# A change to a kernel

A Trainium2 kernel in raw Bass. Each change is traced through the code before it is run; then its result is given, and at the end why.

## The inputs

From the reference program:

~~~python
kernel_name = 'mk_xattn_seq_d4_seqx_r8_e338f8'
~~~

The reference program's inputs, by name, type and shape:

~~~text
x: float32 [64, 128, 128]
ctx_1024: float32 [64, 77, 128]
mask_1xS2_bf0: bool [1, 77]
mask_BxSxS2_ik1: int32 [64, 128, 77]
L0_xattn_ln1_g: float32 [128]
L0_xattn_ln1_b: float32 [128]
L0_xattn_sa_wq: float32 [128, 128]
L0_xattn_sa_bq: float32 [128]
L0_xattn_sa_wk: float32 [128, 128]
L0_xattn_sa_bk: float32 [128]
L0_xattn_sa_wv: float32 [128, 128]
L0_xattn_sa_bv: float32 [128]
L0_xattn_sa_wo: float32 [128, 128]
L0_xattn_sa_bo: float32 [128]
L0_xattn_ln2_g: float32 [128]
L0_xattn_ln2_b: float32 [128]
L0_xattn_ca_wq: float32 [128, 128]
L0_xattn_ca_bq: float32 [128]
L0_xattn_ca_wk: float32 [128, 128]
L0_xattn_ca_bk: float32 [128]
L0_xattn_ca_wv: float32 [128, 128]
L0_xattn_ca_bv: float32 [128]
L0_xattn_ca_wo: float32 [128, 128]
L0_xattn_ca_bo: float32 [128]
L0_xattn_ln3_g: float32 [128]
L0_xattn_ln3_b: float32 [128]
L0_xattn_fc1_w: float32 [128, 512]
L0_xattn_fc1_b: float32 [512]
L0_xattn_fc2_w: float32 [512, 128]
L0_xattn_fc2_b: float32 [128]
L1_xattn_sa_ln_g: float32 [128]
L1_xattn_sa_ln_b: float32 [128]
L1_xattn_sa_in_w: float32 [384, 128]
L1_xattn_sa_in_b: float32 [384]
L1_xattn_sa_out_w: float32 [128, 128]
L1_xattn_sa_out_b: float32 [128]
L1_xattn_ca_q_ln_g: float32 [128]
L1_xattn_ca_q_ln_b: float32 [128]
L1_xattn_ca_kv_ln_g: float32 [128]
L1_xattn_ca_kv_ln_b: float32 [128]
L1_xattn_ca_in_w: float32 [384, 128]
L1_xattn_ca_in_b: float32 [384]
L1_xattn_ca_out_w: float32 [128, 128]
L1_xattn_ca_out_b: float32 [128]
L1_xattn_moe_ln_g: float32 [128]
L1_xattn_moe_ln_b: float32 [128]
L1_xattn_router_w: float32 [8, 128]
L1_xattn_router_b: float32 [8]
L1_xattn_e_fc1_w: float32 [8, 512, 128]
L1_xattn_e_fc1_b: float32 [8, 512]
L1_xattn_e_fc2_w: float32 [8, 128, 512]
L1_xattn_e_fc2_b: float32 [8, 128]
L2_xattn_m_norm_w: float32 [128]
L2_xattn_in_proj_w: float32 [128, 772]
L2_xattn_conv_w: float32 [512, 4]
L2_xattn_conv_b: float32 [512]
L2_xattn_dt_bias: float32 [4]
L2_xattn_A_log: float32 [4]
L2_xattn_D_skip: float32 [4]
L2_xattn_gnorm_w: float32 [256]
L2_xattn_out_proj_w: float32 [256, 128]
L2_xattn_ca_ln_w: float32 [128]
L2_xattn_ca_ln_b: float32 [128]
L2_xattn_Wq: float32 [128, 128]
L2_xattn_Wk: float32 [128, 128]
L2_xattn_Wv: float32 [128, 128]
L2_xattn_Wo: float32 [128, 128]
L3_xattn_Wq: float32 [128, 128]
L3_xattn_bq: float32 [128]
L3_xattn_Wk: float32 [128, 128]
L3_xattn_bk: float32 [128]
L3_xattn_Wv: float32 [128, 128]
L3_xattn_bv: float32 [128]
L3_xattn_Wo: float32 [128, 128]
L3_xattn_bo: float32 [128]
L3_xattn_ln_g: float32 [128]
L3_xattn_ln_b: float32 [128]
~~~

## The kernel

This version passes the check below. Parts that the changes do not touch are left out, as marked.

~~~python
from contextlib import ExitStack
import numpy as np
import concourse.bass as bass
from concourse import mybir
F32 = mybir.dt.float32
BF16 = mybir.dt.bfloat16
I32 = mybir.dt.int32
U8 = mybir.dt.uint8
ALU = mybir.AluOpType
ACT = mybir.ActivationFunctionType
AX = mybir.AxisListType
B, L, LC, D = 64, 128, 77, 128
FF = 512
NE = 8
DI, DS, HM, HP = 256, 128, 4, 64
S, NB = 2, 4
# ... lines 17 to 22 left out
BIG = -(2.0 ** 60)
class Attention:
    def __init__(self, name, heads, keys, wq, wk, wv, wo, bq=None, bk=None, bv=None, bo=None,
                 rope=False, mask=None, norm=None, kv_norm=None):
        self.name, self.heads, self.keys = name, heads, keys
        self.wq, self.wk, self.wv, self.wo = wq, wk, wv, wo
        self.bq, self.bk, self.bv, self.bo = bq, bk, bv, bo
        self.rope, self.mask, self.norm, self.kv_norm = rope, mask, norm, kv_norm
# ... lines 31 to 37 stand in the diff
    Attention("L0s", 16, L, "L0_sa_wq", "L0_sa_wk", "L0_sa_wv", "L0_sa_wo", "L0_sa_bq", "L0_sa_bk", "L0_sa_bv",
              "L0_sa_bo", rope=True, mask="causal", norm=0),
# ... lines 40 to 46 left out
    Attention("L3c", 16, LC, "L3_wq", "L3_wk", "L3_wv", "L3_wo", "L3_bq", "L3_bk", "L3_bv", "L3_bo",
              mask="pairs", norm=9),
]
NORMS = {0: ("L0_ln1_g", "L0_ln1_b"), 1: ("L0_ln2_g", "L0_ln2_b"), 2: ("L0_ln3_g", "L0_ln3_b"),
# ... lines 51 to 88 left out
def attention_steps(a, s):
    t = ATT[a]
    keys, values = [(t.project, a, s, "k")], [("values", a, s)]
    queries = norm_steps(t.norm, s) + [(t.project, a, s, "q")]
    if t.own:
        out = norm_steps(t.norm, s) + keys + [(t.project, a, s, "q")] + values
    else:
# ... lines 96 to 113 stand in the diff
    out += attention_steps(2, s) + attention_steps(3, s)
    out += norm_steps(6, s) + [("route", s), ("gates", s), ("expert_bias", s)]
# ... lines 116 to 120 left out
    out += norm_steps(7, s) + [("step_size", s), ("step_size2", s)]
# ... lines 122 to 129 left out
P, V, A, G, Y = "TensorE", "VectorE", "ScalarE", "GpSimd", "SyncE"
PARTS = {
# ... lines 132 to 142 stand in the diff
    "up": [(P, 0.86), (A, 0.6)], "down": [(P, 3.5), (V, 1.2)],
    "step_size": [(P, 0.1), (V, 0.5), (A, 0.3)], "step_size2": [(V, 2.9)],
    "z": [(P, 0.85), (A, 0.6)], "conv": [(P, 0.85), (V, 3.0), (A, 0.6)], "rows": [(P, 0.43), (V, 1.6)],
    "pairs": [(P, 0.9), (V, 0.7)], "decay_in": [(G, 1.1)], "decay": [(P, 0.85), (A, 0.6)], "weigh": [(G, 1.2)],
# ... lines 147 to 153 stand in the diff
def parts(step):
# ... lines 155 to 161 stand in the diff
    return PARTS[name]
BY_STREAM = ("load", "final", "bias_mlp", "hidden", "mlp", "route", "gates", "expert_bias", "up", "down", "step_size",
# ... lines 164 to 166 left out
    return step[1] if step[0] in BY_STREAM else step[2]
SHARED = [(lambda s: ("hidden", s, 0), lambda s: ("mlp", s)), (lambda s: ("route", s), lambda s: ("gates", s)),
# ... lines 169 to 179 stand in the diff
            out = [(None, ("norm", t.norm, s), None)]
        elif t.kv_norm is not None:
            out = [(None, ("norm", t.kv_norm, s), None)]
# ... lines 183 to 191 stand in the diff
    if kind == "bias_mlp":
# ... lines 193 to 198 left out
        return [(None, ("out", 2, args[1]), None)]
# ... lines 200 to 222 stand in the diff
    if kind == "hidden":
# ... lines 224 to 233 left out
    if kind in ("z", "conv", "step_size"):
# ... lines 235 to 261 left out
def timetable(streams):
# ... lines 263 to 266 left out
    begins, ends, banks = {}, {}, {}
# ... lines 268 to 270 left out
    def place(n, commit):
        step = streams[n][at[n]]
# ... lines 273 to 278 left out
        for option in options:
            floor = 0.0
            while True:
                t, found = floor, []
                for number, (engine, length) in enumerate(length_of):
                    t = max([t, latest.get((n, engine), 0.0)]
                            + [ends[other, theirs or parts(other)[-1][0]] + HOP for mine, other, theirs in waits
# ... lines 286 to 303 left out
                lo, hi = found[k][1], found[k + 1][2] + HOP
# ... lines 305 to 336 left out
        for step in steps:
# ... lines 338 to 355 left out
def plans():
    whole, one = pass_steps(0), pass_steps(1)
    cut = one.index(CUT)
# ... lines 359 to 366 stand in the diff
    return BANKS.get(step[0]) or (ANY if step[0] in WITH_PSUM else None)
class Plan:
    def __init__(self, streams):
        self.begins, self.banks = timetable(streams)
# ... lines 371 to 379 left out
        self.before, last = {}, {}
        for step in self.order[P]:
# ... lines 382 to 390 left out
    def slot(self, step, depth):
        return self.same(step).index(step) % depth
# ... lines 393 to 395 left out
    def earlier(self, step, depth):
        same = self.same(step)
        n = same.index(step) - depth
        return same[n] if n >= 0 else None
def build(nc, x, ctx_rows, ctx_cols, mask_pairs, mask_keys, weights, cols, rows, expert_b2, consts, consts16, out):
    stack = ExitStack()
    with stack:
        def sb(name, shape, dt=F32):
            return stack.enter_context(nc.sbuf_tensor(name, shape, dt))
        sems = {}
        here = [None, None]
        class Signal:
            def __init__(self, name, kind, engine):
                self.sem = stack.enter_context(nc.semaphore(name))
                self.kind, self.engine = kind, engine
                sems[name] = self.sem
            def __call__(self, *other):
                pl, step = here
                other = (self.kind, *other)
                return self.sem, pl.ordinal[self.engine, other] if pl.precedes(other, step) else 0
# ... lines 416 to 420 left out
        b2_sb = sb("b2_sb", [NE, D])
# ... lines 422 to 427 stand in the diff
        def C(name, j=0):
# ... lines 429 to 433 left out
        def K(name):
            o, n = K_AT[name]
            return k_sb[:, o:o + n]
        ident = K("ident")
        ident16 = k16[:, 0:128]
        causal16 = k16[:, 128:256]
# ... lines 440 to 442 left out
        qT = [sb(f"qT{s}", [128, NB * L]) for s in range(S)]
        kT = [sb(f"kT{s}", [128, NB * L]) for s in range(S)]
# ... lines 445 to 462 stand in the diff
        lg = sb("lg", [128, NB, NE])
# ... lines 464 to 468 left out
        gates = [sb(f"gates{s}", [128, NB, NE]) for s in range(S)]
# ... lines 470 to 474 left out
        dt_p = sb("dt_p", [128, NB * HM])
# ... lines 476 to 486 stand in the diff
        loads = [stack.enter_context(nc.semaphore(f"loads{s}")) for s in range(S)]
        preset_link = stack.enter_context(nc.semaphore("preset_link"))
        preset = stack.enter_context(nc.semaphore("preset"))
        fetched = stack.enter_context(nc.semaphore("fetched"))
        fetched_rest = stack.enter_context(nc.semaphore("fetched_rest"))
        stores = [stack.enter_context(nc.semaphore(f"stores{s}")) for s in range(S)]
# ... lines 493 to 498 left out
        sems.update(dve_link=dve_link, pool_link=pool_link)
        mask_ready = Signal("mask_ready", "load", V)
        variance = Signal("variance", "stats", V)
        rstd_ready = Signal("rstd_ready", "stats", G)
        normed = Signal("normed", "norm", V)
# ... lines 504 to 508 left out
        proj_ready = Signal("proj_ready", "project", A)
        rope_made = Signal("rope_made", "rope", P)
        rope_ready = Signal("rope_ready", "rope", V)
        values_made = Signal("values_made", "values", P)
        values_ready = Signal("values_ready", "values", V)
# ... lines 514 to 523 stand in the diff
        heads_ready = Signal("heads_ready", "regroup", V)
# ... lines 525 to 568 left out
        gate_turned = Signal("gate_turned", "turn_gate", P)
# ... lines 570 to 576 stand in the diff
                    "step_size": dt_abs, "z": z_ready, "conv": conv_done, "rows": rows_scaled,
                    "pairs": pairs_ready, "decay": decay_exp, "scan": scan_added, "turn_gate": uT_ready,
                    "mamba_out": mamba_added}
        def bank(pl, step, n=0):
            return ps[:, pl.banks[step][n], :]
        def of_attention(a):
            return ATT[a], ATT[a].keys
# ... lines 584 to 597 left out
        def tell(eng, ins, signal, *own):
            assert (signal.kind, *own) == here[1]
            ins.then_inc(signal.sem, 1)
            eng.wait_ge(*signal(*own))
        def turn_begin(eng, it, share):
# ... lines 603 to 605 left out
            for sem in list(sems.values())[share::5]:
# ... lines 607 to 618 left out
        def _(sp):
            def load(s, it):
                g = it * (S * NB) + s * NB
# ... lines 622 to 628 stand in the diff
            sp.dma_start(r_sb[:], rows.broadcast_to([128, R_N])).then_inc(fetched, 16)
            load(0, 0)
# ... lines 631 to 636 stand in the diff
                    sp.sem_inc(cleared, 1)
                    sp.sem_inc(go, 1)
                    for s in range(S):
                        sp.sem_clear(loads[s])
                    if ("load", 0) in pl.place:
                        load(0, it)
                    for sem in list(sems.values())[4::5]:
                        sp.sem_clear(sem)
                    sp.wait_ge(arrived, it * 8)
                    sp.sem_inc(cleared, 1)
                    sp.sem_inc(go, 1)
                for step in pl.order[Y]:
                    now(pl, step)
                    kind, s = step
                    if kind == "load" and s:
                        sp.wait_ge(*final_normed(s))
                        load(s, it)
                        if pl is FIRST:
                            sp.dma_start(w_sb[:, W_L1:W_N], weights[:, W_L1:W_N]).then_inc(fetched_rest, 16)
                    elif kind == "store":
                        sp.wait_ge(*out_rows(s))
                        g = it * (S * NB) - s * NB
                        sp.dma_start(out[bass.ds(g, NB)].rearrange("b q d -> q b d"), xh[s][:]).then_inc(stores[s], 16)
            all_turns(sp, turn)
            for s in range(S):
# ... lines 662 to 668 stand in the diff
            def turn(pl, it):
                if pl is not FIRST:
                    turn_begin(pe, it, 0)
                for step in pl.order[P]:
                    now(pl, step)
                    kind, args = step[0], step[1:]
                    for old in pl.before[step]:
                        released = RELEASED[old[0]]
                        pe.wait_ge(released.sem, pl.ordinal[released.engine, old])
                    p = bank(pl, step)
                    if kind == "norm":
# ... lines 680 to 683 left out
                        else:
                            pe.wait_ge(*normed(n, s))
# ... lines 686 to 689 left out
                    elif kind in ("project", "rope"):
# ... lines 691 to 698 left out
                        if what == "q" or t.own or t.kv_norm is not None:
                            pe.wait_ge(*hT_ready(t.norm if what == "q" or t.own else t.kv_norm, s))
# ... lines 701 to 706 left out
                        i.then_inc((rope_made if t.rope else projected).sem, 1)
# ... lines 708 to 714 left out
                        i.then_inc(values_made.sem, 1)
# ... lines 716 to 762 stand in the diff
                    elif kind == "turn_out":
                        a, s = args
                        pe.wait_ge(*heads_ready(a, s, NB - 1))
# ... lines 766 to 849 left out
                    elif kind == "decay":
                        s, b = args
                        pe.wait_ge(*decay_in(s, b))
                        mm(p, K("after"), m1a[:, b % 2, :], start=True, stop=True).then_inc(decay_sums.sem, 1)
# ... lines 854 to 878 left out
                        raise AssertionError(kind)
# ... lines 880 to 886 stand in the diff
            def turn(pl, it):
                if pl is not FIRST:
                    turn_begin(act, it, 1)
                for step in pl.order[A]:
# ... lines 891 to 893 left out
                    if kind == "norm":
                        n, s = args
                        _, m = source(n, s)
                        gain, bias = NORMS[n]
                        act.wait_ge(*norm_turned(n, s))
                        o, i = hT[s][:, 0:NB * m], p[:, 0:NB * m]
                        if gain is None:
                            go_act(o, i, ACT.Copy).then_inc(hT_ready.sem, 1)
                        elif bias is None:
                            go_act(o, i, ACT.Copy, scale=C(gain)).then_inc(hT_ready.sem, 1)
                        else:
                            go_act(o, i, ACT.Identity, scale=C(gain), bias=C(bias)).then_inc(hT_ready.sem, 1)
                    elif kind == "project":
# ... lines 907 to 909 left out
                        dst = (qT if what == "q" else kT)[s]
# ... lines 911 to 945 stand in the diff
                        act.wait_ge(*out_turned(a, s))
                        act.wait_ge(*values_made(a, s))
                        if bias:
                            go_act(hT[s][:], p, ACT.Identity, bias=C(bias)).then_inc(outT_ready.sem, 1)
                        else:
                            go_act(hT[s][:], p, ACT.Copy).then_inc(outT_ready.sem, 1)
# ... lines 952 to 958 left out
                    elif kind == "route":
                        (s,) = args
                        act.wait_ge(*logits_ready(s))
                        go_act(ex[:], lg[:], ACT.Exp).then_inc(route_exp.sem, 1)
                    elif kind == "gates":
                        (s,) = args
                        act.wait_ge(*gates_turned(s))
                        go_act(gT[s][:], p[0:NE, :], ACT.Copy).then_inc(gT_ready.sem, 1)
# ... lines 967 to 978 left out
                    elif kind == "step_size":
                        (s,) = args
                        act.wait_ge(*dt_abs(s))
                        go_act(dt_e[:], dt_e[:], ACT.Exp, scale=-1.0).then_inc(dt_exp.sem, 1)
                    elif kind == "z":
# ... lines 984 to 988 left out
                        go_act(zg[:, 2 * h:2 * h + 2, :], p, ACT.Silu).then_inc(z_ready.sem, 1)
                    elif kind == "conv":
                        s, c = args
                        act.wait_ge(*conv_done(s, c))
                        go_act(ch[:, c, :], ch[:, c, :], ACT.Silu).then_inc(conv_ready.sem, 1)
                    elif kind == "decay":
                        s, b = args
                        act.wait_ge(*decay_sums(s, b))
                        go_act(lw[:, b, :], p, ACT.Exp).then_inc(decay_exp.sem, 1)
                    elif kind == "turn_gate":
                        s, c = args
                        act.wait_ge(*gate_turned(s, c))
                        go_act(uT[:, c, :], p, ACT.Copy, scale=C("L2_gnorm", c)).then_inc(uT_ready.sem, 1)
            all_turns(act, turn)
        @block.vector
        def _(dve):
            link = Link(dve, preset_link)
# ... lines 1006 to 1012 stand in the diff
            v_ = nc.vector
            def turn(pl, it):
# ... lines 1015 to 1017 left out
                for step in pl.order[V]:
                    now(pl, step)
                    kind, args = step[0], step[1:]
                    p = bank(pl, step) if step in pl.banks else None
# ... lines 1022 to 1028 stand in the diff
                        if n in (0, NORM_KV):
                            dve.wait_ge(*loaded(s))
# ... lines 1031 to 1042 left out
                    elif kind == "final":
# ... lines 1044 to 1047 left out
                                                 ALU.subtract, ALU.mult)
                        tell(dve, i, final_normed, s)
# ... lines 1050 to 1056 stand in the diff
                        if n == 0 and pl is not FIRST:
                            dve.wait_ge(stores[s], it * 16)
# ... lines 1059 to 1069 left out
                    elif kind == "rope":
                        a, s, what = args
                        t, keys = of_attention(a)
# ... lines 1073 to 1079 stand in the diff
                            return ap[:, 0:NB * m].rearrange("p (b t) -> p b t", b=NB)
                        def table(name):
# ... lines 1082 to 1087 left out
                    elif kind == "values":
# ... lines 1089 to 1091 left out
                        tell(dve, v_.tensor_copy(v1[s][0:keys, 0:NB * t.heads, 0:t.width],
                                                 p[0:keys, :].rearrange("p (n d) -> p n d", d=t.width)), values_ready, a, s)
# ... lines 1094 to 1112 stand in the diff
                        dve.wait_ge(*regrouped(a, s, b))
                        tile = p[:, 0:t.heads * 32].rearrange("p (h w) -> p h w", w=32)
# ... lines 1115 to 1185 left out
                    elif kind == "conv":
# ... lines 1187 to 1194 left out
                        dst = ch[:, c, :].rearrange("p (b t) -> p b t", b=NB)
# ... lines 1196 to 1237 left out
                    elif kind == "gate_norm":
# ... lines 1239 to 1242 left out
                        tell(dve, i, gate_normed, s)
# ... lines 1244 to 1250 stand in the diff
            def turn(pl, it):
# ... lines 1252 to 1254 left out
                for step in pl.order[G]:
# ... lines 1256 to 1266 left out
                    elif kind in ("bias", "bias_mlp"):
# ... lines 1268 to 1272 left out
                        else:
                            pool.wait_ge(*normed(n, s))
# ... lines 1275 to 1292 stand in the diff
                        if b >= 2:
# ... lines 1294 to 1322 left out
def _constants():
    ident = np.eye(128, dtype=np.float32)
# ... lines 1325 to 1330 left out
    earlier = np.broadcast_to((np.arange(8)[None, :] < np.arange(8)[:, None]).reshape(1, 64), (128, 64))
    parts = {"ident": ident, "cos": cos, "sin": sin, "upto": row <= col, "after": row > col,
# ... lines 1333 to 1335 left out
    causal = np.where(col > row, np.float32(BIG), np.float32(0))
    return f32, np.concatenate([ident, causal], axis=1)
def kernel(**inputs):
# ... lines 1339 to 1380 left out
    r.update(L0_fc2_b=v["L0_fc2_b"], L3_ln_g=v["L3_ln_g"], L3_ln_b=v["L3_ln_b"], L1_router_b=v["L1_router_b"],
             L2_dt_bias=v["L2_dt_bias"], L2_A_log=v["L2_A_log"], L2_D=v["L2_D_skip"])
# ... lines 1383 to 1393 left out
    args = []
    for name, a in arrays.items():
        arrays[name] = a = np.ascontiguousarray(a)
        args.append(nc.dram_tensor(name, a.shape, mybir.dt.from_np(a.dtype), kind="ExternalInput").ap())
    args.append(nc.dram_tensor("out", (B, L, D), F32, kind="ExternalOutput").ap())
# ... lines 1399 to 1401 left out
~~~

## The check

Each version is built for the chip and then run in the instruction-level simulator with its race detector on. The run must end, and the outputs must be finite and agree with the reference within bounds. A version can fail by a data race, a semaphore race, a deadlock, NaN or inf, wrong values, a read of memory that it has not written, or a refusal by the build. The simulator fills memory that was never written with NaN and refuses most reads of bytes that still belong to an earlier tile.

## Change 1, to the kernel above

~~~diff
--- before.py
+++ after.py
@@ -31,7 +31,7 @@
         self.project = "rope" if rope else "project"
         self.own = keys == L
         self.width = D // heads
-        self.halves = heads // 8
+        self.per = heads // 4
         self.quads = heads // 4
         self.scale = self.width ** -0.5
 ATT = [
@@ -96,18 +96,20 @@
         out = (norm_steps(t.kv_norm, s) if t.kv_norm is not None else []) + keys + values + queries
     if t.bo:
         out.append(("bias", a, s))
-    units = [(b, h) for b in range(NB) for h in range(t.halves)]
-    for n in range(len(units) + 2):
-        if n < len(units):
-            out += [("spread", a, s, *units[n]), ("scores", a, s, *units[n])]
-        if 3 <= n and units[n - 3][1] == t.halves - 1:
-            out.append(("regroup", a, s, units[n - 3][0]))
-        if 2 <= n:
-            out.append(("mix", a, s, *units[n - 2]))
-        if 1 <= n <= len(units):
-            b, h = units[n - 1]
-            out += [("turn", a, s, b, 2 * h + q) for q in range(2)]
-    return out + [("regroup", a, s, NB - 1), ("turn_out", a, s), ("out", a, s)]
+    for n in range(NB + 3):
+        if n < NB:
+            out += [("spread", a, s, n), ("spread_q", a, s, n), ("scores", a, s, n, 0)]
+        if 1 <= n <= NB:
+            out.append(("turn_max", a, s, n - 1))
+        if n < NB:
+            out.append(("scores", a, s, n, 1))
+        if 1 <= n <= NB:
+            out += [("scores_t", a, s, n - 1, h) for h in range(2)]
+        if 3 <= n:
+            out.append(("regroup", a, s, n - 3))
+        if 2 <= n <= NB + 1:
+            out.append(("mix", a, s, n - 2))
+    return out + [("turn_out", a, s), ("out", a, s)]
 def pass_steps(s):
     out = [("load", s)] + attention_steps(0, s) + attention_steps(1, s)
     out += norm_steps(2, s) + [("bias_mlp", s)] + [("hidden", s, c) for c in range(FC)] + [("mlp", s)]
@@ -132,11 +134,13 @@
     "load": [(Y, 3.0), (V, 0.3)], "stats": [(V, 1.5), (G, 1.0)], "norm": [(V, 1.1), (P, 0.45), (A, 0.6)],
     "final": [(V, 1.0)], "bias": [(G, 1.2)], "bias_mlp": [(G, 1.2)],
     "project": [(P, 0.85), (A, 0.5)], "rope": [(P, 1.7), (V, 2.2)], "values": [(P, 0.9), (V, 0.6)],
-    "spread": [(G, 1.9)], "scores": [(P, 1.71), (V, 2.4), (A, 0.95)],
-    "scores masked": [(P, 2.15), (V, 2.4), (A, 0.95)], "scores77 masked": [(P, 1.3), (V, 1.55), (A, 0.61)],
+    "spread": [(G, 1.05)], "spread77": [(G, 0.7)], "spread_q": [(G, 1.05)],
+    "scores": [(P, 0.65), (V, 1.25)], "scores masked": [(P, 1.1), (V, 1.25)],
+    "scores77": [(P, 0.5), (V, 0.8)], "scores77 masked": [(P, 0.8), (V, 0.8)],
+    "turn_max": [(P, 0.15), (V, 0.7)],
+    "scores_t": [(P, 1.1), (A, 1.05)], "scores_t masked": [(P, 1.55), (A, 1.05)],
     "project77": [(P, 0.52), (A, 0.35)], "values77": [(P, 0.87), (V, 0.6)],
-    "spread77": [(G, 1.2)], "scores77": [(P, 1.03), (V, 1.55), (A, 0.61)],
-    "turn": [(P, 0.43), (A, 0.5)], "mix": [(P, 0.6), (A, 0.3)], "regroup": [(P, 0.43), (V, 0.5)],
+    "mix": [(P, 0.7), (A, 0.6)], "regroup": [(P, 0.43), (V, 0.55)],
     "turn_out": [(P, 0.45), (A, 0.6)], "out": [(P, 0.85), (V, 0.7)],
     "hidden": [(P, 0.85), (A, 0.6)], "mlp": [(P, 3.5), (V, 0.65)],
     "route": [(P, 0.1), (V, 0.8), (A, 0.3)], "gates": [(V, 3.1), (P, 0.5), (A, 0.5)], "expert_bias": [(P, 0.87), (V, 0.6)],
@@ -147,7 +151,7 @@
     "scan": [(P, 1.7), (V, 0.7), (G, 1.2)], "gate_stats": [(V, 2.4), (G, 1.0)], "gate_norm": [(V, 1.1)],
     "turn_gate": [(P, 0.43), (A, 0.5)], "mamba_out": [(P, 1.7), (V, 0.7)], "store": [(G, 2.4), (Y, 0.1)],
 }
-TABLE = {"scores": "exp", "route": "exp", "step_size": "exp", "decay": "exp", "up": "gelu", "hidden": "tanh",
+TABLE = {"scores_t": "exp", "route": "exp", "step_size": "exp", "decay": "exp", "up": "gelu", "hidden": "tanh",
          "z": "silu", "conv": "silu"}
 SWITCH = 1.3
 HOP = 0.8
@@ -155,7 +159,9 @@
     name = step[0]
     if name in ("spread", "scores", "values") and not ATT[step[1]].own:
         name += "77"
-    if name.startswith("scores") and ATT[step[1]].mask:
+    if name in ("scores", "scores77") and ATT[step[1]].mask:
+        name += " masked"
+    if name == "scores_t" and ATT[step[1]].mask in ("causal", "pairs"):
         name += " masked"
     if name == "project" and step[3] == "k" and not ATT[step[1]].own:
         name += "77"
@@ -169,11 +175,10 @@
           (lambda s: ("up", s, 0, 0), lambda s: ("mamba_out", s))]
 def inputs_of(step):
     kind, args = step[0], step[1:]
-    if kind in ("project", "rope", "values", "bias", "spread", "scores", "turn", "mix", "regroup", "out"):
+    if kind in ("project", "rope", "values", "bias", "spread", "spread_q", "scores", "turn_max", "scores_t", "mix",
+                "regroup", "out"):
         a, s = args[:2]
         t = ATT[a]
-        last = (NB - 1, ATT[a - 1].halves - 1)
-        units = [(b, h) for b in range(NB) for h in range(t.halves)]
     if kind in ("project", "rope", "values"):
         of = "v" if kind == "values" else args[2]
         if of == "q" or t.own:
@@ -183,9 +188,9 @@
         else:
             out = [(None, ("load", s), Y)]
         if a and of == "k":
-            out.append((parts(step)[1][0], ("spread", a - 1, s, *last), None))
+            out.append((parts(step)[1][0], ("scores_t", a - 1, s, NB - 1, 1), P))
         if a and of == "v":
-            out.append((V, ("mix", a - 1, s, *last), P))
+            out.append((V, ("mix", a - 1, s, NB - 1), P))
         return out
     if kind == "bias":
         return [(None, ("norm", t.norm, s), V if t.norm != NORM_NONE else P)]
@@ -200,23 +205,31 @@
     if kind == "stats" and args[0] in (0, NORM_KV):
         return [(None, ("load", args[1]), Y)]
     if kind == "spread":
-        n = units.index(args[2:])
+        b = args[2]
         return ([(None, (t.project, a, s, "k"), None)]
-                + ([(None, ("scores", a, s, *units[n - 2]), P)] if n >= 2 else []))
+                + ([(None, ("scores", a, s, b - 2, 1), P)] if b >= 2 else []))
+    if kind == "spread_q":
+        b = args[2]
+        return ([(None, (t.project, a, s, "q"), None)]
+                + ([(None, ("scores_t", a, s, b - 2, 1), P)] if b >= 2 else []))
     if kind == "scores":
-        n = units.index(args[2:])
-        return ([(None, ("spread", *args), None), (None, (t.project, a, s, "q"), None)]
-                + ([(V, ("turn", a, s, units[n - 2][0], 2 * units[n - 2][1] + 1), P)] if n >= 2 else []))
-    if kind == "turn":
-        n = units.index((args[2], args[3] // 2))
-        return ([(None, ("scores", a, s, *units[n]), None)]
-                + ([(A, ("mix", a, s, *units[n - 1]), P)] if n >= 1 else []))
+        b = args[2]
+        return ([(None, ("spread", a, s, b), None), (None, (t.project, a, s, "q"), None)]
+                + ([(V, ("turn_max", a, s, b - 2), P)] if b >= 2 else []))
+    if kind == "turn_max":
+        b = args[2]
+        return ([(None, ("scores", a, s, b, 1), None)]
+                + ([(V, ("scores_t", a, s, b - 1, 1), P)] if b >= 1 else []))
+    if kind == "scores_t":
+        b = args[2]
+        return ([(None, ("turn_max", a, s, b), None), (None, ("spread_q", a, s, b), None)]
+                + ([(A, ("mix", a, s, b - 2 + args[3]), P)] if b >= 2 - args[3] else []))
     if kind == "mix":
-        return ([(None, ("turn", *args[:3], 2 * args[3] + q), None) for q in range(2)]
-                + [(None, ("values", a, s), None)]
-                + ([(A, ("regroup", a, s, args[2] - 1), P)] if args[2] and not args[3] else []))
+        b = args[2]
+        return ([(None, ("scores_t", a, s, b, h), None) for h in range(2)] + [(None, ("values", a, s), None)]
+                + ([(A, ("regroup", a, s, b - 1), P)] if b else []))
     if kind == "regroup":
-        return [(None, ("mix", *args, t.halves - 1), None)]
+        return [(None, ("mix", *args), None)]
     if kind == "out":
         return [(None, ("turn_out", a, s), None)] + ([(V, ("bias", a, s), None)] if t.bo else [])
     s = stream_of(step)
@@ -359,8 +372,9 @@
     head, tail = one[:cut], one[cut:]
     return [whole, head], [whole, tail + head], [tail]
 ANY = [(7,), (6,), (5,), (4,)]
-BANKS = {"scores": [(0, 1), (2, 3)], "rope": [(4, 5), (6, 7), (0, 1), (2, 3)], "turn": [(4,), (5,), (6,)]}
-WITH_PSUM = ("turn", "mix", "regroup", "norm", "values", "project", "turn_out", "out", "hidden", "mlp", "route", "gates",
+PAIRS = [(0, 1), (2, 3), (4, 5)]
+BANKS = {"scores": PAIRS, "scores_t": PAIRS, "rope": [(4, 5), (6, 7), (0, 1), (2, 3)]}
+WITH_PSUM = ("turn_max", "mix", "regroup", "norm", "values", "project", "turn_out", "out", "hidden", "mlp", "route", "gates",
              "expert_bias", "up", "down", "step_size", "z", "conv", "rows", "pairs", "decay", "scan", "turn_gate",
              "mamba_out")
 def banks_of(step):
@@ -422,6 +436,11 @@
         mk8 = sb("mk8", [128, LC], U8)
         mk16 = sb("mk16", [128, LC], BF16)
         a_neg = sb("a_neg", [128, HM])
+        mkc8 = sb("mkc8", [LC, 1], U8)
+        key_bias = sb("key_bias", [LC, 1])
+        ones = sb("ones", [128, L])
+        in_group = {8: sb("in_group8", [128, 4]), 16: sb("in_group16", [128, 2])}
+        max_row = sb("max_row", [128, 4])
         def W(name, a=0, b=None):
             o, n = W_AT[name]
             return w_sb[:, o + a:o + (n if b is None else b)]
@@ -445,18 +464,19 @@
         cx = [sb(f"cx{s}", [LC, NB, D]) for s in range(S)]
         cT = [sb(f"cT{s}", [128, NB * LC]) for s in range(S)]
         v1 = [sb(f"v1_{s}", [128, NB * 16, 32]) for s in range(S)]
-        mp32 = [sb(f"mp32_{s}", [128, NB, LC], I32) for s in range(S)]
         mp16 = [sb(f"mp16_{s}", [128, NB, LC], BF16) for s in range(S)]
         st = [sb(f"st{s}", [128, NB, 6]) for s in range(S)]
         mv = [sb(f"mv{s}", [128, NB, 2]) for s in range(S)]
         var = [sb(f"var{s}", [128, NB]) for s in range(S)]
         rstd = [sb(f"rstd{s}", [128, NB]) for s in range(S)]
         tmp = sb("tmp", [128, NB * L])
-        kx = [sb(f"kx{s}", [128, 2, 8 * L]) for s in range(S)]
-        pr = [sb(f"pr{s}", [128, 2, 8 * L]) for s in range(S)]
-        pt = [sb(f"pt{s}", [128, 2, 4 * L]) for s in range(S)]
+        kx = [sb(f"kx{s}", [128, 2, 4 * L]) for s in range(S)]
+        qx = [sb(f"qx{s}", [128, 2, 4 * L]) for s in range(S)]
+        pt = [sb(f"pt{s}", [128, 3, 8 * L]) for s in range(S)]
         og = sb("og", [128, 2, 4 * L])
-        mx = sb("mx", [128, 2, 8])
+        mp32 = [qx[s][:, 0, 0:NB * LC].bitcast(I32).rearrange("p (b k) -> p b k", b=NB) for s in range(S)]
+        mx = [sb(f"mx{s}", [128, 2, 128]) for s in range(S)]
+        mxs = [sb(f"mxs{s}", [128, 4 * L]) for s in range(S)]
         rc = sb("rc", [128, 16])
         hid = sb("hid", [128, FC * NB * L])
         h1 = sb("h1", [128, 2, FC * NB * L])
@@ -476,11 +496,11 @@
         dtv = sb("dtv", [128, NB, HM])
         dta = sb("dta", [128, NB, HM])
         gm = sb("gm", [128, NB, L])
-        m1a = sb("m1a", [128, 2, HM * L])
         lw = sb("lw", [128, NB, HM * L])
         ch = h1[:, 0, :].rearrange("p (c t) -> p c t", c=4)
         zg = h1[:, 1, 0:NB * DI].rearrange("p (b i) -> p b i", b=NB)
         uT = h1[:, 1, 0:2 * NB * L].rearrange("p (c t) -> p c t", c=2)
+        m1a = h1[:, 1, NB * DI:2 * NB * DI].rearrange("p (n i) -> p n i", n=2)
         dbx = sb("dbx", [128, NB, DI])
         yg = sb("yg", [128, NB, DI])
         ps = stack.enter_context(nc.psum_tensor("ps", [128, 8, 512], F32))
@@ -514,10 +534,12 @@
         bias_added = Signal("bias_added", "bias", G)
         keys_spread = Signal("keys_spread", "spread", G)
         scores_made = Signal("scores_made", "scores", P)
-        scores_shifted = Signal("scores_shifted", "scores", V)
-        probs_ready = Signal("probs_ready", "scores", A)
-        probs_turned = Signal("probs_turned", "turn", P)
-        probsT_ready = Signal("probsT_ready", "turn", A)
+        queries_spread = Signal("queries_spread", "spread_q", G)
+        max_ready = Signal("max_ready", "scores", V)
+        max_turned = Signal("max_turned", "turn_max", P)
+        max_spread = Signal("max_spread", "turn_max", V)
+        scoresT_made = Signal("scoresT_made", "scores_t", P)
+        probsT_ready = Signal("probsT_ready", "scores_t", A)
         mixed = Signal("mixed", "mix", P)
         gathered = Signal("gathered", "mix", A)
         regrouped = Signal("regrouped", "regroup", P)
@@ -570,7 +592,7 @@
         uT_ready = Signal("uT_ready", "turn_gate", A)
         mamba_made = Signal("mamba_made", "mamba_out", P)
         mamba_added = Signal("mamba_added", "mamba_out", V)
-        RELEASED = {"scores": scores_shifted, "turn": probsT_ready, "mix": gathered, "regroup": heads_ready,
+        RELEASED = {"scores": max_ready, "turn_max": max_spread, "scores_t": probsT_ready, "mix": gathered, "regroup": heads_ready,
                     "norm": hT_ready, "project": proj_ready, "rope": rope_ready, "values": values_ready, "turn_out": outT_ready,
                     "out": x_updated, "hidden": hidden_ready, "mlp": mlp_added, "route": logits_ready,
                     "gates": gT_ready, "expert_bias": expert_bias_added, "up": up_ready, "down": down_added,
@@ -622,7 +644,7 @@
                 sp.dma_start(xs[s][:], x[bass.ds(g, NB)].rearrange("b q d -> q b d")).then_inc(loads[s], 16)
                 sp.dma_start(cx[s][:], ctx_rows[bass.ds(g, NB)].rearrange("b q d -> q b d")).then_inc(loads[s], 16)
                 sp.dma_start(cT[s][:], ctx_cols[:, bass.ds(g * LC, NB * LC)]).then_inc(loads[s], 16)
-                sp.dma_start(mp32[s][:], mask_pairs[bass.ds(g, NB)].rearrange("b q k -> q b k")).then_inc(loads[s], 16)
+                sp.dma_start(mp32[s], mask_pairs[bass.ds(g, NB)].rearrange("b q k -> q b k")).then_inc(loads[s], 16)
             sp.dma_start(k_sb[:], consts).then_inc(fetched, 16)
             sp.dma_start(k16[:], consts16).then_inc(fetched, 16)
             sp.dma_start(c_sb[:], cols).then_inc(fetched, 16)
@@ -631,6 +653,7 @@
             sp.dma_start(w_sb[:, 0:W_L1], weights[:, 0:W_L1]).then_inc(fetched, 16)
             sp.dma_start(mk8[:], mask_keys.broadcast_to([128, LC])).then_inc(fetched, 16)
             sp.dma_start(b2_sb[:], expert_b2).then_inc(fetched, 16)
+            sp.dma_start(mkc8[:], mask_keys.rearrange("o k -> k o")).then_inc(fetched, 16)
             def turn(pl, it):
                 if pl is not FIRST:
                     sp.wait_ge(arrived, it * 8 - 4)
@@ -662,7 +685,7 @@
                 sp.wait_ge(stores[s], TURNS * 16)
         @block.tensor
         def _(pe):
-            pe.wait_ge(fetched, 16 * 7)
+            pe.wait_ge(fetched, 16 * 8)
             pe.wait_ge(preset, PRESETS)
             mm = nc.tensor.matmul
             tr = nc.tensor.transpose
@@ -716,47 +739,67 @@
                     elif kind == "scores":
                         a, s, b, h = args
                         t, keys = of_attention(a)
-                        pe.wait_ge(*keys_spread(a, s, b, h))
+                        pe.wait_ge(*keys_spread(a, s, b))
                         first = b == 0 and h == 0
                         if first:
                             pe.wait_ge(*(rope_ready if t.rope else proj_ready)(a, s, "q"))
                         mask = {"causal": causal16, "keys": mk16[:], "pairs": mp16[s][:, b, :], None: None}[t.mask]
                         if first and t.mask == "pairs":
                             pe.wait_ge(*mask_ready(s))
-                        k = kx[s][:, pl.slot(step, 2), :]
+                        n = t.per * keys
                         for j in range(2):
-                            o = bank(pl, step, j)[:, 0:4 * keys]
-                            i = mm(o, qT[s][:, b * L:(b + 1) * L], k[:, 4 * j * keys:4 * (j + 1) * keys],
-                                   start=True, stop=mask is None)
-                            if mask is not None:
-                                i = mm(o.rearrange("p (h k) -> p h k", h=4), ident16,
-                                       mask.unsqueeze(1).broadcast_to([128, 4, keys]), start=False, stop=True)
+                            g = 32 * (2 * h + j)
+                            i = mm(bank(pl, step, j)[:, 0:n], qT[s][g:g + 32, b * L:(b + 1) * L],
+                                   kx[s][g:g + 32, b % 2, 0:n], start=True, stop=mask is None)
+                        if mask is not None:
+                            for j in range(2):
+                                i = mm(bank(pl, step, j)[:, 0:n].rearrange("p (h k) -> p h k", h=t.per), ident16,
+                                       mask.unsqueeze(1).broadcast_to([128, t.per, keys]), start=False, stop=True)
                         i.then_inc(scores_made.sem, 1)
-                    elif kind == "turn":
-                        a, s, b, q = args
-                        t, keys = of_attention(a)
-                        unit = ("scores", a, s, b, q // 2)
-                        pe.wait_ge(*probs_ready(*unit[1:]))
-                        for j in range(4):
-                            c = (4 * (q % 2) + j) * keys
-                            i = tr(p[0:keys, j * L:(j + 1) * L], pr[s][:, pl.slot(unit, 2), c:c + keys], ident)
-                        i.then_inc(probs_turned.sem, 1)
+                    elif kind == "turn_max":
+                        a, s, b = args
+                        pe.wait_ge(*max_ready(a, s, b, 1))
+                        tr(p[:, 0:L], mx[s][:, b % 2, :], ident).then_inc(max_turned.sem, 1)
+                    elif kind == "scores_t":
+                        a, s, b, h = args
+                        t, keys = of_attention(a)
+                        if b == 0 and h == 0:
+                            pe.wait_ge(*(rope_ready if t.rope else proj_ready)(a, s, "k"))
+                        pe.wait_ge(*queries_spread(a, s, b))
+                        pe.wait_ge(*max_spread(a, s, b))
+                        mask = {"causal": causal16, "keys": None, "pairs": mp16[s][:, b, :], None: None}[t.mask]
+                        n = t.per * L
+                        for j in range(2):
+                            g = 32 * (2 * h + j)
+                            mm(bank(pl, step, j)[0:keys, 0:n], kT[s][g:g + 32, b * keys:(b + 1) * keys],
+                               qx[s][g:g + 32, b % 2, 0:n], start=True, stop=False)
+                        if mask is not None:
+                            for j in range(2):
+                                mm(bank(pl, step, j)[0:keys, 0:n].rearrange("p (h k) -> p h k", h=t.per), mask,
+                                   ident16.unsqueeze(1).broadcast_to([128, t.per, L]), start=False, stop=False)
+                        for j in range(2):
+                            g = 32 * (2 * h + j)
+                            i = mm(bank(pl, step, j)[0:keys, 0:n], ones[g:g + 32, 0:keys],
+                                   mxs[s][g:g + 32, 0:n], start=False, stop=True)
+                        i.then_inc(scoresT_made.sem, 1)
                     elif kind == "mix":
-                        a, s, b, h = args
-                        t, keys = of_attention(a)
-                        if b == 0 and h == 0:
+                        a, s, b = args
+                        t, keys = of_attention(a)
+                        if b == 0:
                             pe.wait_ge(*values_ready(a, s))
-                        for q in range(2):
-                            pe.wait_ge(*probsT_ready(a, s, b, 2 * h + q))
-                            for j in range(4):
-                                i = mm(ps[32 * j:32 * j + 32, pl.banks[step][0], q * L:(q + 1) * L],
-                                       v1[s][0:keys, b * t.heads + 8 * h + 4 * q + j, :],
-                                       pt[s][0:keys, q, j * L:(j + 1) * L], start=True, stop=True)
+                        pe.wait_ge(*probsT_ready(a, s, b, 1))
+                        for n in range(t.heads):
+                            q, j = divmod(n, 4)
+                            h, k = divmod(n, t.heads // 2)
+                            i = mm(ps[32 * j:32 * j + 32, pl.banks[step][0], q * L:(q + 1) * L],
+                                   v1[s][0:keys, b * t.heads + n, :],
+                                   pt[s][0:keys, pl.slot(("scores_t", a, s, b, h), 3), k * L:(k + 1) * L],
+                                   start=True, stop=True)
                         i.then_inc(mixed.sem, 1)
                     elif kind == "regroup":
                         a, s, b = args
                         t, keys = of_attention(a)
-                        pe.wait_ge(*gathered(a, s, b, t.halves - 1))
+                        pe.wait_ge(*gathered(a, s, b))
                         for q in range(t.quads):
                             i = tr(p[:, q * L:(q + 1) * L], og[:, s, q * L:(q + 1) * L], ident)
                         i.then_inc(regrouped.sem, 1)
@@ -880,7 +923,7 @@
             all_turns(pe, turn)
         @block.scalar
         def _(act):
-            act.wait_ge(fetched, 16 * 7)
+            act.wait_ge(fetched, 16 * 8)
             nc.scalar.activation(a_neg[:], R("L2_A_log"), ACT.Exp).then_inc(preset, 1)
             act.wait_ge(preset, PRESETS)
             go_act = nc.scalar.activation
@@ -911,35 +954,33 @@
                         act.wait_ge(*projected(*args))
                         bias = t.bq if what == "q" else t.bk
                         if what == "k" and a:
-                            act.wait_ge(*keys_spread(a - 1, s, NB - 1, ATT[a - 1].halves - 1))
+                            act.wait_ge(*scoresT_made(a - 1, s, NB - 1, 1))
                         if bias:
                             go_act(dst[:, 0:n], p[:, 0:n], ACT.Identity, bias=C(bias)).then_inc(proj_ready.sem, 1)
                         else:
                             go_act(dst[:, 0:n], p[:, 0:n], ACT.Copy).then_inc(proj_ready.sem, 1)
-                    elif kind == "scores":
+                    elif kind == "scores_t":
                         a, s, b, h = args
                         t, keys = of_attention(a)
-                        act.wait_ge(*scores_shifted(*args))
-                        v = pr[s][:, pl.slot(step, 2), 0:8 * keys]
-                        go_act(v, v, ACT.Exp, scale=t.scale).then_inc(probs_ready.sem, 1)
-                    elif kind == "turn":
-                        a, s, b, q = args
-                        t, keys = of_attention(a)
-                        old = pl.earlier(("mix", a, s, b, q // 2), 1)
+                        act.wait_ge(*scoresT_made(*args))
+                        old = pl.earlier(step, 3)
                         if old:
-                            act.wait_ge(*mixed(*old[1:]))
-                        act.wait_ge(*probs_turned(*args))
-                        go_act(pt[s][0:keys, q % 2, :], p[0:keys, :], ACT.Copy).then_inc(probsT_ready.sem, 1)
+                            act.wait_ge(*mixed(*old[1:4]))
+                        lo, n = pl.banks[step][0], t.per * L
+                        dst = pt[s][0:keys, pl.slot(step, 3), 0:2 * n].rearrange("p (c n) -> p c n", c=2)
+                        if t.mask == "keys":
+                            go_act(dst, ps[0:keys, lo:lo + 2, 0:n], ACT.Exp, scale=t.scale, bias=key_bias[:])\
+                                .then_inc(probsT_ready.sem, 1)
+                        else:
+                            go_act(dst, ps[0:keys, lo:lo + 2, 0:n], ACT.Exp, scale=t.scale).then_inc(probsT_ready.sem, 1)
                     elif kind == "mix":
-                        a, s, b, h = args
+                        a, s, b = args
                         t, keys = of_attention(a)
                         act.wait_ge(*mixed(*args))
-                        if b and not h:
-                            act.wait_ge(*regrouped(a, s, b - 1))
-                        elif a and not h:
-                            act.wait_ge(*regrouped(a - 1, s, NB - 1))
-                        go_act(og[:, s, 2 * h * L:2 * (h + 1) * L], p[:, 0:2 * L], ACT.Copy)\
-                            .then_inc(gathered.sem, 1)
+                        old = pl.earlier(("regroup", a, s, b), 1)
+                        if old:
+                            act.wait_ge(*regrouped(*old[1:]))
+                        go_act(og[:, s, 0:t.quads * L], p[:, 0:t.quads * L], ACT.Copy).then_inc(gathered.sem, 1)
                     elif kind == "turn_out":
                         a, s = args
                         bias = ATT[a].bv
@@ -1006,7 +1047,14 @@
             for t in v1:
                 link(nc.vector.memset(t[:], 0.0))
                 link(nc.vector.memset(t[:, :, ONE:ONE + 1], 1.0))
-            dve.wait_ge(fetched, 16 * 7)
+            for t in mx:
+                link(nc.vector.memset(t[:], 0.0))
+            link(nc.vector.memset(ones[:], 1.0))
+            dve.wait_ge(fetched, 16 * 8)
+            link(nc.vector.tensor_reduce(in_group[8][:], K("heads16").rearrange("p (g j) -> p j g", g=4), AX.X, ALU.add))
+            link(nc.vector.tensor_reduce(in_group[16][:], K("heads8").rearrange("p (g j) -> p j g", g=4), AX.X, ALU.add))
+            link(nc.vector.tensor_reduce(max_row[:], ident.rearrange("p (g j) -> p j g", g=4)[:, 0:4, :], AX.X, ALU.add))
+            link(nc.vector.tensor_scalar(key_bias[:], mkc8[:], 0.0, BIG * ATT[4].scale, ALU.not_equal, ALU.mult))
             nc.vector.tensor_scalar(mk16[:], mk8[:], 0.0, BIG, ALU.not_equal, ALU.mult).then_inc(preset, 1)
             dve.wait_ge(preset, PRESETS)
             link = Link(dve, dve_link)
@@ -1022,7 +1070,7 @@
                     if kind == "load":
                         (s,) = args
                         dve.wait_ge(*loaded(s))
-                        tell(dve, v_.tensor_scalar(mp16[s][:], mp32[s][:], 0.0, BIG, ALU.is_equal, ALU.mult), mask_ready, s)
+                        tell(dve, v_.tensor_scalar(mp16[s][:], mp32[s], 0.0, BIG, ALU.is_equal, ALU.mult), mask_ready, s)
                     elif kind == "stats":
                         n, s = args
                         src, m = source(n, s)
@@ -1050,7 +1098,7 @@
                     elif kind == "norm":
                         n, s = args
                         if n == NORM_NONE:
-                            tell(dve, v_.tensor_copy(rc[:, 0:1], mx[:, 0, 0:1]), normed, n, s)
+                            tell(dve, v_.tensor_copy(rc[:, 0:1], var[s][:, 0:1]), normed, n, s)
                             continue
                         src, m = source(n, s)
                         dve.wait_ge(*rstd_ready(n, s))
@@ -1073,7 +1121,7 @@
                         m = L if what == "q" else keys
                         dst = (qT if what == "q" else kT)[s]
                         if what == "k" and a:
-                            dve.wait_ge(*keys_spread(a - 1, s, NB - 1, ATT[a - 1].halves - 1))
+                            dve.wait_ge(*scoresT_made(a - 1, s, NB - 1, 1))
                         dve.wait_ge(*rope_made(*args))
                         bias = t.bq if what == "q" else t.bk
                         def by_batch(ap):
@@ -1094,19 +1142,26 @@
                     elif kind == "scores":
                         a, s, b, h = args
                         t, keys = of_attention(a)
+                        if h == 0:
+                            old = pl.earlier(("turn_max", a, s, b), 2)
+                            if old:
+                                dve.wait_ge(*max_turned(*old[1:]))
                         dve.wait_ge(*scores_made(*args))
-                        m = mx[:, s, :]
                         lo = pl.banks[step][0]
-                        tile = ps[:, lo:lo + 2, 0:4 * keys].rearrange("p c (h k) -> p c h k", h=4)
-                        link(v_.tensor_reduce(m, tile, AX.X, ALU.max, negate=True))
-                        old = pl.earlier(step, 2)
+                        tile = ps[:, lo:lo + 2, 0:t.per * keys].rearrange("p c (h k) -> p c h k", h=t.per)
+                        m = mx[s][:, b % 2, 64 * h:64 * (h + 1)].rearrange("p (c k) -> p c k", c=2)[:, :, 0:t.per]
+                        tell(dve, v_.tensor_reduce(m, tile, AX.X, ALU.max, negate=True), max_ready, *args)
+                    elif kind == "turn_max":
+                        a, s, b = args
+                        t, keys = of_attention(a)
+                        old = pl.earlier(("scores_t", a, s, b, 1), 2)
                         if old:
-                            for q in range(2):
-                                dve.wait_ge(*probs_turned(*old[1:4], 2 * old[4] + q))
-                        dst = pr[s][:, pl.slot(step, 2), 0:8 * keys].rearrange("p (c h k) -> p c h k", c=2, h=4)
+                            dve.wait_ge(*scoresT_made(*old[1:]))
+                        dve.wait_ge(*max_turned(*args))
                         tell(dve, v_.tensor_tensor(
-                            dst, tile, m.rearrange("p (c h) -> p c h", c=2).unsqueeze(3).broadcast_to([128, 2, 4, keys]),
-                            ALU.add), scores_shifted, *args)
+                            mxs[s][:, 0:t.per * L].rearrange("p (h q) -> p h q", h=t.per),
+                            p[:, 0:L].unsqueeze(1).broadcast_to([128, t.per, L]),
+                            max_row[:, 0:t.per].unsqueeze(2).broadcast_to([128, t.per, L]), ALU.mult), max_spread, *args)
                     elif kind == "regroup":
                         a, s, b = args
                         t, keys = of_attention(a)
@@ -1244,7 +1299,7 @@
             all_turns(dve, turn)
         @block.gpsimd
         def _(pool):
-            pool.wait_ge(fetched, 16 * 7)
+            pool.wait_ge(fetched, 16 * 8)
             pool.wait_ge(preset, PRESETS)
             link = Link(pool, pool_link)
             g_ = nc.gpsimd
@@ -1275,18 +1330,29 @@
                         tell(pool, g_.tensor_tensor(xs[s][:], xs[s][:], R(row).unsqueeze(1).broadcast_to([128, NB, D]),
                                                     ALU.add), bias_added if kind == "bias" else mlp_biased, *args)
                     elif kind == "spread":
-                        a, s, b, h = args
-                        t, keys = of_attention(a)
-                        if b == 0 and h == 0:
+                        a, s, b = args
+                        t, keys = of_attention(a)
+                        if b == 0:
                             pool.wait_ge(*(rope_ready if t.rope else proj_ready)(a, s, "k"))
-                        old = pl.earlier(step, 2)
+                        old = pl.earlier(("scores", a, s, b, 1), 4)
                         if old:
                             pool.wait_ge(*scores_made(*old[1:]))
-                        dst = kx[s][:, pl.slot(step, 2), 0:8 * keys].rearrange("p (h k) -> p h k", h=8)
-                        masks = K("heads16")[:, 8 * h:8 * h + 8] if t.heads == 16 else K("heads8")
                         tell(pool, g_.tensor_tensor(
-                            dst, kT[s][:, b * keys:(b + 1) * keys].unsqueeze(1).broadcast_to([128, 8, keys]),
-                            masks.unsqueeze(2).broadcast_to([128, 8, keys]), ALU.mult), keys_spread, *args)
+                            kx[s][:, b % 2, 0:t.per * keys].rearrange("p (h k) -> p h k", h=t.per),
+                            kT[s][:, b * keys:(b + 1) * keys].unsqueeze(1).broadcast_to([128, t.per, keys]),
+                            in_group[t.width][:].unsqueeze(2).broadcast_to([128, t.per, keys]), ALU.mult), keys_spread, *args)
+                    elif kind == "spread_q":
+                        a, s, b = args
+                        t, keys = of_attention(a)
+                        if b == 0:
+                            pool.wait_ge(*(rope_ready if t.rope else proj_ready)(a, s, "q"))
+                        old = pl.earlier(("scores_t", a, s, b, 1), 4)
+                        if old:
+                            pool.wait_ge(*scoresT_made(*old[1:]))
+                        tell(pool, g_.tensor_tensor(
+                            qx[s][:, b % 2, 0:t.per * L].rearrange("p (h q) -> p h q", h=t.per),
+                            qT[s][:, b * L:(b + 1) * L].unsqueeze(1).broadcast_to([128, t.per, L]),
+                            in_group[t.width][:].unsqueeze(2).broadcast_to([128, t.per, L]), ALU.mult), queries_spread, *args)
                     elif kind == "decay_in":
                         s, b = args
                         pool.wait_ge(*dt_ready(s))
~~~

### Trace

1. The hunks, in order.
- `self.halves` becomes `self.per = heads // 4`.
- `attention_steps` emits a new order per batch: `spread`, `spread_q`, `scores` (h = 0, 1), `turn_max`, `scores_t` (h = 0, 1), `regroup`, `mix`.
- `PARTS`, `TABLE`, `parts` and `inputs_of` are rewritten for these kinds.
- `BANKS` gives `scores` and `scores_t` the pairs (0,1), (2,3), (4,5).
- Buffers: `pr` goes; `kx` is halved; `qx`, `mxs`, `ones`, `in_group`, `max_row`, `mkc8` and `key_bias` are new; `pt` has three slots of 8*L; `mx` is per stream; `mp32` aliases `qx`; `m1a` aliases `h1`.
- Signals and `RELEASED` are renamed; `fetched` goes from 7 to 8 DMAs.
- The bodies on all engines are rewritten.

2. Space. Per partition: `kx` -8192 bytes, `pr` -16384, `qx` +8192, `pt` +16384, `mp32` -2464, `mx` 64 to 2048, `mxs` +4096, `m1a` -4096, `ones` +512, and a few small tiles. The net is well under 1 KiB. The full total cannot be formed.

3. Startup. Seven transfers existed (`k_sb`, `k16`, `c_sb`, `r_sb`, `w_sb`, `mk8`, `b2_sb`); `mkc8` makes eight, and four engines wait for `16 * 8`. The new constants go through `link` on VectorE before the `preset` increment of `mk16`, so every reader behind `preset` finds them written. `mx` is zeroed whole, so the transpose of all 128 columns reads no NaN.

4. Is the head layout right? With 16 heads, width is 8 and `per` is 4; group g has partitions 32g..32g+31 and four heads. `in_group[8]` sums `heads16` over g=4 and leaves head mod 4. With 8 heads, width is 16, `per` is 2 and `in_group[16]` has two columns. `mx` puts head (2h+c, k) at column 64h+32c+k, so after the transpose it sits on partition 32(2h+c)+k. `max_row[p,j]` is 1 where p % 32 == j, so the `ones[g:g+32]` product adds exactly the negated maximum of head j. The mask as stationary operand against the identity gives mask[q,k] at [k,q]. In `mix`, n = 13 of 16 gives h=1, k=5: c=1, index 1, group 3, head 13. The values agree.

5. Are the row tiles legal? `scores` runs K=32 at g = 0 and 32 (h=0) or 64 and 96 (h=1), each j into its own bank. The Trainium skill's PSUM page says that two row tiles in one bank collide; here, within one step, bank j sees only row tile g of that j, and full-height mask matmuls; across steps TensorE waits for the release of the bank's previous holder (`pl.before`). Outputs are at most 512 fp32, one bank. `start=True` opens each group, and no other group is open in that bank. In `mix` each matmul has `start=True` and nothing accumulates. The operands are legal.

6. Does `mp32` over `qx` clash? The mask DMA writes 308 words of slot 0. VectorE reads them at `load`, and `tell` waits for that completion. `spread_q` at b = 0 waits for `rope_ready(0, s, "q")`, a later VectorE increment. The next load of stream 1 waits for `final_normed`, downstream of every `scores_t`. The alias closes there.

7. `m1a` takes words 1024..2047 of `h1[:, 1]`; `zg` and `uT` take 0..1023. In the timetable `SHARED` keeps `up` to `mamba_out` exclusive between the streams. Within one stream `decay_in` waits for `dt_ready`, behind the expert sums. No overlap is seen.

8. WAR on the small rings. `kx[b % 2]`: `earlier(("scores", .., 1), 4)` is (b-2, 1). `qx` uses the same distance over `scores_t`. `mx[b % 2]` waits for `max_turned(b-2)`. `mxs` is single and waits for `scoresT_made(b-1, 1)`. In the step list each of those producers stands before its waiter: `turn_max(b)` is in trip b+1 and `scores_t(b-1, 1)` in trip b. `kT` is rewritten after `scoresT_made(a-1, s, NB-1, 1)`. `og` waits for the previous `regroup`, listed before `mix` in the same trip.

9. Now `pt`, three slots. The writer is ACT: `old = pl.earlier(step, 3)`, then `act.wait_ge(*mixed(*old[1:4]))`. Within one attention the indices are (0,0)=0, (0,1)=1, (1,0)=2, (1,1)=3. In slots, (1,1) reuses slot 0, which holds (0,0); its reader is `mix(0)`. Later (2,1), index 5, reuses the slot of (1,0), read by `mix(1)`. So (b,1) needs `mix(b-1)`. `inputs_of` says the same: `("mix", a, s, b - 2 + args[3])`.

10. Where does `mix(b-1)` stand? Trip n = 2 of `attention_steps` appends `spread(2)`, `spread_q(2)`, `scores(2,0)`, `turn_max(1)`, `scores(2,1)`, `scores_t(1,0)`, `scores_t(1,1)`, then `mix(0)`. So `mix(0)` follows `scores_t(1,1)`. Trip 3 has `scores_t(2,1)` before `mix(1)`, and trip 4 `scores_t(3,1)` before `mix(2)`. The h = 0 half is fine: (2,0) needs `mix(0)`, listed in trip 2. The removed code had `mix(units[n-2])` before `turn(units[n-1])` in each trip, so its single-depth wait always looked backward.

11. What becomes of a forward wait? `Signal.__call__` returns `pl.ordinal[...] if pl.precedes(other, step) else 0`. The body of `precedes` is left out. Its use constrains it: `plans` has a stream `tail + head`, where a tail step may name a head step present in the same plan but run in the previous turn. Such a call must yield 0, so membership alone cannot be the test; a comparison of position or time fits. By either, `mix(0)` does not precede `scores_t(1,1)`, and the wait is for 0, which always passes.

12. Consequence. TensorE finishes `scores_t(1,1)`, increments `scoresT_made`, and goes on to `mix(0)`, reading `pt[s]` slot 0. ACT, released by the same increment, writes `pt[s]` slot 0 with the Exp. Nothing else orders the two: the bank-release waits stand in TensorE's queue and do not hold ACT, and `probsT_ready(0, 1)` covers only older writes. That is an unordered read and write of SBUF.

13. Other readings. If `precedes` is coarser, the wait is real and ACT holds until TensorE reaches `mix(0)`; TensorE needs nothing from that ACT step in its own stream, so this may run. `timetable` indexes `ends[other, ...]` for a step not yet placed; its filter is left out, and without one the lookup would stop the build.

14. Weighing. Layout, operands, aliases and startup close. The fault met first is the third-slot reuse of `pt`, in the first attention at b = 1, h = 1, where the guard names a step listed later. The forecast is a data race between the ACT write and the TensorE `mix` read, with the reservation that `precedes` is unseen.

Verdict before the run: it fails with a data race (chance of passing: 36 in 100).

### Result

The version failed with a data race.

~~~text
RaceCondition: Single-core race (core 0)
WRITE(pt0) without proper synchronization with prior op READ(pt0) which is PE instruction #98, but this WRITE is only synchronized with PE instructions through #97.
Prior Instruction I-336 :  PE Matmult wait:S[probsT_ready]>=2 out=[dt.float32@ps_set+3584:[[4096, 32], [1, 128]]] in=[dt.float32@pt0_set:[[3072, 128], [1, 128]], dt.float32@v1_0_set:[[2048, 128], [1, 32]]] start_tensor_calc=True stop_tensor_calc=True tile_size=(128, 32) tile_position=(0, 0) 
Current Instruction I-7426 : ACT Activation wait:S[mixed]>=0 out=[dt.float32@pt0_set:[[3072, 128], [1, 1024]]] in=[dt.float32@ps_set:[[4096, 128], [1, 1024]], 0, 0.3535533905932738, 0] func=ActivationFunctionType.Exp  update:S[probsT_ready]++1
~~~

## Trying a fix

Step 12 found it: `WRITE(pt0)` is the ACT Exp of `scores_t(1,1)`; its `mixed>=0` is the zero wait, and PE #98 is `mix(0)`, while ACT is ordered only through #97. Listing `mix(n - 2)` before the h = 1 `scores_t` supplies a backward wait.

~~~diff
--- before.py
+++ after.py
@@ -105,9 +105,11 @@
             out.append(("scores", a, s, n, 1))
         if 1 <= n <= NB:
-            out += [("scores_t", a, s, n - 1, h) for h in range(2)]
+            out.append(("scores_t", a, s, n - 1, 0))
         if 3 <= n:
             out.append(("regroup", a, s, n - 3))
         if 2 <= n <= NB + 1:
             out.append(("mix", a, s, n - 2))
+        if 1 <= n <= NB:
+            out.append(("scores_t", a, s, n - 1, 1))
     return out + [("turn_out", a, s), ("out", a, s)]
 def pass_steps(s):
~~~

Every `scores_t(b, 1)` now follows `mix(b - 1)`, so its depth-three guard names an earlier step. `regroup` still precedes the `mix` that overwrites `og`, and the `mx`, `mxs`, `kx` and `qx` guards still look backward. No space or count changes. The altered order gives a new timetable and bank choice; an unprinted wait or a fault hidden behind the first race is the remaining risk. Chance of passing: 80 in 100.

The patched version passed the check.

The pass agrees with the reading that the reordered step list gives the guard a real count; the body of `precedes` and the new count are not printed, and the version was not run on a chip. The patch cures the fault through the guard that was already there and adds no wait instruction, but gives up TensorE running half 1 of `scores_t` ahead of the previous batch's `mix`. "Every `scores_t(b, 1)`" is too wide: at b = 0 an attention has no `mix(b - 1)`, and the guard there names the previous attention's last `mix`, listed earlier, or nothing. Another place, not run, is `pt`: four slots, with depth 4 in the slot index and the guard, so that each half reuses a slot read by `mix(b - 2)`. It takes 8192 more bytes per partition, and the lines shown do not tell whether they fit.

## Why change 1 failed

The deciding rule is in the code: `Signal.__call__` gives `else 0` for a step that does not precede the waiter, so a guard written for the right step still protects nothing if the order lists that step later. Before the change, each trip listed `mix` for unit n - 2 ahead of `turn` for unit n - 1, so the guard looked backward. A chip could be harmed (not run): the Trainium skill's overview calls unsynchronised concurrent access to the same memory a real hazard.

The trace in hindsight. Steps 9 to 12 decided it and hold. Recomputed: the slot indices, the per-partition byte changes (net +32 for the named sizes, before the few small tiles), the 308 mask words, head 13's place and the ring distances; all hold. Step 1's list is not the exact order: within a trip `turn_max` stands between the two halves of `scores`, and within a batch `mix` comes before `regroup`; step 10 gives the order correctly.

Step 11 inferred the left-out body of `precedes`; the printed wait confirms its outcome and rules out step 13's coarser reading, in which the wait would be real. Step 13's other doubt, a build stopped in `timetable`, is settled too, since the program was built and simulated. Step 7 leaned on left-out lines for `dt_ready`; the patched version keeps that alias, and its pass raises no objection in the simulator.

To carry over. When a change deepens or re-splits a ring whose guard is computed from a step order, find for each producer the consumer of the slot it reuses and check that this consumer is listed earlier, or that some other wait orders the reuse after it; here a guard naming a later step silently becomes a wait for 0.
